# A change to a kernel

A Trainium2 kernel in raw Bass. Each change is traced through the code before it is run; then its result is given, and at the end why.

## The inputs

From the reference program:

~~~python
kernel_name = 'mk_adj_preln_d1_adj_r2_0b76ef'
_drawn_inputs = setup_inputs
def setup_inputs(seed: int=0):
    np.random.seed(seed)
    _w = jnp.asarray
    def _rec_inputs():
        import jax
        import jax.numpy as jnp
        _gk = jax.random.key(seed)
        x = -0.0005207 + 1.001 * jax.random.normal(jax.random.fold_in(_gk, 1), (4096, 128), jnp.float32)
        _w = (1.0 + jnp.arange(4096, dtype=jnp.float32)) ** (-0.5)
        _w = _w / _w.mean()
        _pij = jnp.clip(0.00195312 * _w[:, None] * _w[None, :], 0.0, 1.0)
        _a = jax.random.uniform(jax.random.fold_in(_gk, 2), (4096, 4096)) < _pij
        adj = _a.astype(jnp.int32)
        return (x, adj)
    x, adj = _rec_inputs()
    def _L0_gnn_setup():
        import jax, jax.numpy as jnp
        import numpy as np
        N, IN_DIM, OUT_DIM = (4096, 128, 128)
        NEG_INF = -1000000000.0
        key = jax.random.key(seed)
        k1, k2, k3, k4 = jax.random.split(key, 4)
        X = jax.random.normal(k1, (N, IN_DIM), dtype=jnp.float32)
        A = jax.random.randint(k2, (N, N), 0, 2).astype(jnp.int32)
        W_fc = jax.random.normal(k3, (IN_DIM, OUT_DIM), dtype=jnp.float32) * (1.0 / np.sqrt(IN_DIM))
        b_fc = jnp.zeros((OUT_DIM,), dtype=jnp.float32)
        w_att = jax.random.normal(k4, (2 * OUT_DIM,), dtype=jnp.float32) * (1.0 / np.sqrt(2 * OUT_DIM))
        b_att = jnp.zeros((), dtype=jnp.float32)
        return {'X': X, 'A': A, 'W_fc': W_fc, 'b_fc': b_fc, 'w_att': w_att, 'b_att': b_att}
    _L0_gnn_all = _L0_gnn_setup()
    _L0_gnn_in = {k: v for k, v in _L0_gnn_all.items() if k in ('W_fc', 'b_fc', 'w_att', 'b_att')}
    del _L0_gnn_all
    return {'x': x, 'adj': adj, 'L0_gnn_W_fc': _L0_gnn_in['W_fc'], 'L0_gnn_b_fc': _L0_gnn_in['b_fc'], 'L0_gnn_w_att': _L0_gnn_in['w_att'], 'L0_gnn_b_att': _L0_gnn_in['b_att']}
def setup_inputs(seed=0):
    import zlib
    import numpy as np
    out = dict(_drawn_inputs(seed))
    spreads = {'L0_gnn_b_fc': (0.0, 0.1)}
    factors = {}
    for name, (base, spread) in spreads.items():
        noise = np.random.default_rng([zlib.crc32(name.encode()), seed]).standard_normal(out[name].shape)
        drawn = base * np.exp(spread * noise) if base else spread * noise
        out[name] = jnp.asarray(drawn.astype(out[name].dtype))
    for name, factor in factors.items():
        out[name] = (out[name] * factor).astype(out[name].dtype)
    return out
~~~

## The kernel

This version passes the check below. Parts that the changes do not touch are left out, as marked.

~~~python
from contextlib import ExitStack
import concourse.bass as bass
from concourse import mybir
P = 128
BLOCK = 512
ALU = mybir.AluOpType
ACT = mybir.ActivationFunctionType
BF16 = mybir.dt.bfloat16
F32 = mybir.dt.float32
F32R = mybir.dt.float32r
I32 = mybir.dt.int32
AX_X = mybir.AxisListType.X
RMAX = bass.bass_isa.ReduceOp.max
# ... lines 14 to 26 stand in the diff
        step = 4 if width == 1 else 1
        out += [(g, t, step) for t in range(0, tiles, step)]
    return out
def gnn_kernel(nc, x, adj_0, adj_1, adj_2, adj, w_fc, w_fc_t, b_fc, w_att, a_att, b_att, out):
    N, D = x.shape
    T = N // P
# ... lines 33 to 38 stand in the diff
    COUNT = [sum(u[0] == g for u in UNITS) for g in range(len(GROUPS))]
    LAST = len(UNITS) - 1
    LAST_GROUP = len(GROUPS) - 1
    SPLITS = [(0, 1), (1, 2), (2, 4)] + [(t, t + PER) for t in range(PER, T, PER)]
    assert D == P and all(c % 2 == 0 for c in COUNT)
    def split_of(t):
        return next(i for i, (t0, t1) in enumerate(SPLITS) if t0 <= t < t1)
# ... lines 46 to 49 left out
    with ExitStack() as ctx:
        def sb(name, shape, dt):
            return ctx.enter_context(nc.sbuf_tensor(name, shape, dt))
        def sem(name):
            return ctx.enter_context(nc.semaphore(name))
        ring = sb("ring", [P, RING, 4 * BLOCK], I32)
        mask = sb("mask", [P, MASKS, 4 * BLOCK], F32R)
        mask_16 = mask[:].rearrange("p m n -> p (m n)").bitcast(BF16).rearrange("p (m n two) -> p m n two", m=MASKS, two=2)
        x_sb = sb("x_sb", [P, T, D], F32)
        relu = sb("relu", [P, T, D], F32)
        high = sb("high", [P, T, D], F32R)
        low = sb("low", [P, T, D], F32R)
        weighted = sb("weighted", [P, 2, PER * D], F32)
        high_bits = sb("high_bits", [P, 2, PER * D], I32)
        row_sum = weighted[:, 0, :].rearrange("p (t d) -> p t d", t=PER)
        ones_over_n = weighted[:, 1, 0:P]
        sums_T = sb("sums_T", [P, 4, BLOCK], F32)
        den_rows = sb("den_rows", [P, BLOCK], F32)
        w_cols = sb("w_cols", [P, T, 32], BF16)
        pick = sb("pick", [P, 4], F32)
        ones_col = sb("ones_col", [P, 1], F32)
        w_sb = sb("w_sb", [P, D], F32)
        w_T = sb("w_T", [P, D], F32)
        a_cols = sb("a_cols", [P, 2], F32)
# ... lines 74 to 83 stand in the diff
        neg_mean = sb("neg_mean", [P, T], F32)
        mean_diff = sb("mean_diff", [P, T], F32)
        var = sb("var", [P, T], F32)
        rstd = sb("rstd", [P, T], F32)
        minus_half_var = sb("minus_half_var", [P, T], F32)
        newton = sb("newton", [P, T], F32)
        seed = sb("seed", [P, T], I32)
        d_dot = sb("d_dot", [P, T], F32)
        d_raw = sb("d_raw", [P, T], F32)
# ... lines 93 to 109 stand in the diff
        wide = ring[:].rearrange("p r n -> p (r n)").rearrange("p (b j) -> p b j", j=N)
        gen_adj = wide[:, 0, :]
        gen_d = wide[:, 1, :].bitcast(F32)
        gen_score = wide[:, 2, :].bitcast(F32)
# ... lines 114 to 120 stand in the diff
        gen_inv_sum = sb("gen_inv_sum", [P, 1], F32)
        d_scratch = nc.dram_tensor("d_scratch", [P, T], F32)
# ... lines 123 to 130 stand in the diff
        ps_gen_sums = bank[:, 2, 0:P]
        ps_gen = bank[:, 3, 0:D]
# ... lines 133 to 144 stand in the diff
        v_in_psum = sem("v_in_psum")
        vector_chain = sem("vector_chain")
# ... lines 147 to 157 stand in the diff
        weighted_ready = sem("weighted_ready")
        high_bits_ready = sem("high_bits_ready")
        high_ready = sem("high_ready")
        low_ready = sem("low_ready")
        masks_ready = sem("masks_ready")
# ... lines 163 to 165 left out
        pairs_done = sem("pairs_done")
# ... lines 167 to 170 left out
        results_ready = sem("results_ready")
        last_results_ready = sem("last_results_ready")
        row_sum_ready = sem("row_sum_ready")
        mean_in_psum = sem("mean_in_psum")
        mean_wide_ready = sem("mean_wide_ready")
        mean_H_in_psum = sem("mean_H_in_psum")
        neg_min_ready = sem("neg_min_ready")
        neg_min_all_ready = sem("neg_min_all_ready")
        path_chosen = sem("path_chosen")
        out_stored = sem("out_stored")
# ... lines 181 to 187 left out
        gen_chain = sem("gen_chain")
# ... lines 189 to 195 left out
        gen_result_ready = sem("gen_result_ready")
        gen_out_stored = sem("gen_out_stored")
        x_v = x.rearrange("(p t) d -> p t d", p=P)
        out_v = out.rearrange("(p t) d -> p t d", p=P)
        adj_v = adj.rearrange("(p t) j -> p t j", p=P)
# ... lines 201 to 208 stand in the diff
                if n >= RING:
                    sp.wait_ge(masks_ready, n - RING + 1)
                if n < LAST:
                    cols = step * GROUPS[g][1] * BLOCK
                    sp.dma_start(ring[:, slot, 0:cols], adj_g[g][t0 // step]).then_inc(adj_landed[slot], 16)
                else:
# ... lines 215 to 220 stand in the diff
                sp.wait_ge(gen_d_ready, 1)
                sp.dma_start(d_scratch.ap(), d_logit[:]).then_inc(gen_d_stored, 16)
                sp.wait_ge(gen_d_stored, 16)
                sp.dma_start(gen_d, d_scratch.ap().rearrange("p t -> (p t)").partition_broadcast(P)).then_inc(gen_d_landed, 16)
                sp.wait_ge(out_stored, 16 * (BLOCKS - 1 + PER))
                with sp.Fori(0, T) as s:
                    sp.wait_ge(gen_tile_free, s + 1)
                    sp.dma_start(gen_adj, adj_v[:, bass.ds(s, 1), :].rearrange("p o j -> p (o j)")).then_inc(gen_rows_landed, 16)
                    sp.dma_start(gen_x[:], x_v[:, bass.ds(s, 1), :].rearrange("p o d -> p (o d)")).then_inc(gen_rows_landed, 16)
                    sp.wait_ge(gen_result_ready, s + 1)
                    sp.dma_start(out_v[:, bass.ds(s, 1), :].rearrange("p o d -> p (o d)"), gen_x[:]).then_inc(gen_out_stored, 16)
                    sp.wait_ge(gen_out_stored, s * 16 + 16)
                    sp.sem_inc(gen_tile_free, 1)
# ... lines 234 to 295 stand in the diff
                        act.wait_ge(products_done, b0)
                    nc.scalar.copy(sums_T[:, b, :], bank[:, b, :]).then_inc(sums_copied, 1)
                if g < LAST_GROUP:
                    act.wait_ge(pairs_done, pairs_before(g + 1))
# ... lines 300 to 306 stand in the diff
            act.wait_ge(out_stored, 16 * (BLOCKS - 1 + PER))
            act.wait_ge(path_chosen, 1)
            general = act.value_load(flag[0:1, 0:1], min_val=0, max_val=1)
            with act.If(general != 0):
                with act.Fori(0, T) as s:
                    act.wait_ge(gen_scores_ready, s + 1)
                    nc.scalar.activation(gen_prob, gen_score, ACT.Exp, bias=gen_neg_max[:],
                                         accum_out=gen_sum[:]).then_inc(gen_probs_ready, 1)
# ... lines 315 to 323 left out
        def _(dve):
            chain = [0]
            def link(ins):
                chain[0] += 1
                ins.then_inc(vector_chain, 1)
                dve.wait_ge(vector_chain, chain[0])
            def mask_unit(n):
                g, _, step = UNITS[n]
                cols = step * GROUPS[g][1] * BLOCK
                dve.wait_ge(adj_landed[n % RING], 16 * (n // RING + 1))
                if n >= MASKS:
# ... lines 335 to 344 stand in the diff
                dve.wait_ge(weighted_ready, u + 1)
                if u >= 2:
                    dve.wait_ge(high_ready, u - 1)
                nc.vector.tensor_scalar(high_bits[:, u % 2, 0:cols], weighted[:, u % 2, 0:cols].bitcast(I32), HIGH_BITS, None,
                                        ALU.bitwise_and).then_inc(high_bits_ready, 1)
                dve.wait_ge(high_bits_ready, u + 1)
                nc.vector.tensor_tensor(low[:, t0:t1, :].rearrange("p t d -> p (t d)"), weighted[:, u % 2, 0:cols],
                                        high_bits[:, u % 2, 0:cols].bitcast(F32), ALU.subtract).then_inc(low_ready, 1)
# ... lines 353 to 362 left out
            def result_of(g, b, done):
                b0, width = GROUPS[g]
                k = b0 + b
                for m in range(PER):
                    row = x_sb[:, k * PER + m, :]
                    col = slice(m * width + b, m * width + b + 1)
                    nc.vector.scalar_tensor_tensor(out=row, in0=mean_H[:], scalar=is_empty[:, col], in1=row,
                                                   op0=ALU.mult, op1=ALU.add).then_inc(vector_chain, 1)
                    chain[0] += 1
                dve.wait_ge(products_done, k + 1)
                dve.wait_ge(vector_chain, chain[0])
                for m in range(PER):
                    row = x_sb[:, k * PER + m, :]
                    col = slice(m * width + b, m * width + b + 1)
                    last = nc.vector.scalar_tensor_tensor(out=row, in0=bank[:, OUT_BANK + k % 2, m * D:(m + 1) * D],
                                                          scalar=inv_den[:, col], in1=row, op0=ALU.mult, op1=ALU.add)
                    if done is last_results_ready:
# ... lines 380 to 472 stand in the diff
                            t = local * PER + i
                            if local == 0:
                                last = nc.vector.tensor_scalar(row_sum[:, i, :], relu[:, t, :], rstd[:, t:t + 1], None, ALU.mult)
                            else:
                                last = nc.vector.scalar_tensor_tensor(out=row_sum[:, i, :], in0=relu[:, t, :], scalar=rstd[:, t:t + 1],
                                                                      in1=row_sum[:, i, :], op0=ALU.mult, op1=ALU.add)
                        link(last)
                    if local == CHUNKS:
# ... lines 481 to 483 left out
                        nc.vector.tensor_tensor(row_sum[:, 0, :], row_sum[:, 0, :], row_sum[:, 1, :], ALU.add).then_inc(row_sum_ready, 1)
                    if local == 12:
                        dve.wait_ge(mean_in_psum, 1)
                        nc.vector.tensor_copy(mean_wide[:], ps_mean).then_inc(mean_wide_ready, 1)
                    if local == 14:
                        dve.wait_ge(mean_H_in_psum, 1)
# ... lines 490 to 508 stand in the diff
            inverse_of(LAST_GROUP)
            result_of(LAST_GROUP, 0, last_results_ready)
            dve.wait_ge(path_chosen, 1)
            general = dve.value_load(flag[0:1, 0:1], min_val=0, max_val=1)
            with dve.If(general != 0):
# ... lines 514 to 519 left out
                for t in range(T):
                    last = nc.vector.scalar_tensor_tensor(out=low[:, t, :], in0=relu[:, t, :], scalar=1.0, in1=v_rows[:, 0, :],
                                                          op0=ALU.mult, op1=ALU.mult, accum_out=s_logit[:, t:t + 1])
                last.then_inc(gen_setup, 1)
                dve.wait_ge(gen_setup, 2)
                nc.vector.tensor_scalar(s_logit[:], s_logit[:], b_logits[:, 0:1], None, ALU.add).then_inc(gen_setup, 1)
                dve.wait_ge(gen_setup, 3)
                dve.wait_ge(gen_d_landed, 16)
# ... lines 528 to 534 stand in the diff
                                                   op0=ALU.is_gt, op1=ALU.mult).then_inc(gen_chain, 1)
                    dve.wait_ge(gen_chain, s * 6 + 2)
                    nc.vector.tensor_scalar(gen_score, gen_adj, 0.0, 1.0, ALU.is_gt, ALU.subtract).then_inc(gen_chain, 1)
                    dve.wait_ge(gen_chain, s * 6 + 3)
# ... lines 539 to 545 stand in the diff
                    dve.wait_ge(gen_chain, s * 6 + 6)
                    dve.wait_ge(gen_out_in_psum, s + 1)
                    nc.vector.scalar_tensor_tensor(out=gen_x[:], in0=ps_gen, scalar=gen_inv_sum[:], in1=gen_x[:],
                                                   op0=ALU.mult, op1=ALU.add).then_inc(gen_result_ready, 1)
            dve.end_ifs()
        @block.tensor
        def _(pe):
            pe.wait_ge(w_T_landed, 16)
# ... lines 554 to 564 stand in the diff
                if n < LAST:
                    pe.wait_ge(masks_ready, n + 1)
                for i in range(step):
                    t = t0 + i
                    if n == LAST:
# ... lines 570 to 580 left out
                    for b in range(width):
                        cols = slice((i * width + b) * BLOCK, (i * width + b + 1) * BLOCK)
                        last = nc.tensor.matmul(bank[:, b, :], low[:, t, :], mask[:, n % MASKS, cols],
                                                start=False, stop=(t == T - 1))
                        if t == T - 1:
                            last.then_inc(sums_done, 1)
            def denominators(first):
                g = UNITS[first][0]
# ... lines 589 to 596 stand in the diff
                        t = t0 + q // width
                        last = nc.tensor.matmul(bank[32 * q:32 * q + 32, DEN_BANK, :], w_cols[:, t, :],
                                                mask_16[:, n % MASKS, q * BLOCK:(q + 1) * BLOCK, 1],
                                                start=(n == FIRST[g]), stop=(n == FIRST[g] + COUNT[g] - 1),
                                                tile_position=(0, 32 * q))
# ... lines 602 to 613 left out
            def products(g, b):
# ... lines 615 to 618 left out
                for m in range(PER):
                    last = nc.tensor.matmul(bank[:, OUT_BANK + k % 2, m * D:(m + 1) * D],
                                            sums_T[:, b, m * P:(m + 1) * P], w_sb[:], start=True, stop=True)
                last.then_inc(products_done, 1)
            for n in range(0, LAST, 2):
                g = UNITS[n][0]
                sums(n)
# ... lines 626 to 647 stand in the diff
                        products(1, 2)
            products(LAST_GROUP, 0)
            den_columns(LAST_GROUP)
            pe.wait_ge(path_chosen, 1)
            general = pe.value_load(flag[0:1, 0:1], min_val=0, max_val=1)
# ... lines 653 to 675 left out
def kernel(x, adj, L0_gnn_W_fc, L0_gnn_b_fc, L0_gnn_w_att, L0_gnn_b_att):
# ... lines 677 to 681 left out
    a, b_att = np.asarray(L0_gnn_w_att), np.asarray(L0_gnn_b_att)
    n, d = x.shape
    tiles = n // P
    adj_t = adj.reshape(P, tiles, P, tiles).transpose(3, 2, 1, 0).reshape(tiles, P, n)
    parts = {}
    for g, (b0, width) in enumerate(GROUPS):
        step = 4 if width == 1 else 1
# ... lines 689 to 695 left out
    ins = [nc.dram_tensor(k, v.shape, mybir.dt.from_np(v.dtype), kind="ExternalInput").ap() for k, v in arrays.items()]
# ... lines 697 to 699 left out
~~~

## The check

Each version is built for the chip and then run in the instruction-level simulator with its race detector on. The run must end, and the outputs must be finite and agree with the reference within bounds. A version can fail by a data race, a semaphore race, a deadlock, NaN or inf, wrong values, a read of memory that it has not written, or a refusal by the build. The simulator fills memory that was never written with NaN and refuses most reads of bytes that still belong to an earlier tile.

## Change 1, to the kernel above

~~~diff
--- before.py
+++ after.py
@@ -14,13 +14,14 @@
 NEG_INF = -1.0e9
 EPS = 1.0e-5
 TINY = 1.0e-30
-MAX_SPREAD = 40.0
+MAX_SPREAD = 60.0
 LOWEST_SCORE = -9.0e8
 HALF_NORM = 5.7
 HIGH_BITS = -4096
 GROUPS = [(0, 4), (4, 3), (7, 1)]
 RING = 10
 MASKS = 4
+STAGES = [(0, 4), (4, 16), (16, 32)]
 def units_of(tiles):
     out = []
     for g, (_, width) in enumerate(GROUPS):
@@ -33,6 +34,7 @@
     BLOCKS = N // BLOCK
     PER = BLOCK // P
     CHUNKS = T // PER
+    STAGE_OF = [next(k for k, (t0, t1) in enumerate(STAGES) if t0 <= t < t1) for t in range(T)]
     adj_g = [adj_0, adj_1, adj_2]
     UNITS = units_of(T)
     FIRST = [min(n for n, u in enumerate(UNITS) if u[0] == g) for g in range(len(GROUPS))]
@@ -74,10 +76,13 @@
         a_wide = sb("a_wide", [P, 2, P], F32)
         v_rows = sb("v_rows", [P, 2, D], F32)
         product = sb("product", [P, D], F32)
-        b_row = sb("b_row", [P, D], F32)
-        a_row = sb("a_row", [P, 2, D], F32)
+        line = sb("line", [1, 3 * D + 1], F32)
+        lines = sb("lines", [P, 3 * D + 1], F32)
+        b_row = lines[:, 0:D]
+        a_row = lines[:, D:3 * D].rearrange("p (c d) -> p c d", c=2)
+        b_att_col = lines[:, 3 * D:3 * D + 1]
         ident = sb("ident", [P, P], F32)
-        minus_ones = sb("minus_ones", [1, P], F32)
+        ones_row = sb("ones_row", [1, P], F32)
         mean_wide = sb("mean_wide", [P, P], F32)
         mean_H = sb("mean_H", [P, D], F32)
         stats = sb("stats", [P, T, 6], F32)
@@ -93,17 +98,15 @@
         w_j = sb("w_j", [P, T], F32)
         w_rest = sb("w_rest", [P, T], F32)
         w_over_std = sb("w_over_std", [P, T], F32)
-        d_max = sb("d_max", [P, 1], F32)
-        d_top = sb("d_top", [1, 1], F32)
-        minus_D = sb("minus_D", [P, 1], F32)
+        dst_square = sb("dst_square", [P, 1], F32)
+        minus_bound = sb("minus_bound", [P, 1], F32)
         den = sb("den", [P, 16], F32)
         is_empty = sb("is_empty", [P, 16], F32)
         inv_den = sb("inv_den", [P, 16], F32)
         neg_min = sb("neg_min", [P, 1], F32)
         neg_min_all = sb("neg_min_all", [P, 1], F32)
-        ab_prod = sb("ab_prod", [P, 2, D], F32)
+        ab_prod = a_wide[:]
         b_logits = sb("b_logits", [P, 2], F32)
-        b_att_col = sb("b_att_col", [P, 1], F32)
         v_square = sb("v_square", [P, 1], F32)
         fits = sb("fits", [P, 2], F32)
         flag = sb("flag", [P, 1], I32)
@@ -114,7 +117,7 @@
         gen_prob = wide[:, 3, :].bitcast(F32)
         d_logit = sb("d_logit", [P, T], F32)
         s_logit = sb("s_logit", [P, T], F32)
-        gen_x = sb("gen_x", [P, D], F32)
+        gen_x = mean_wide
         gen_sums_T = sums_T[:, 0, 0:P]
         gen_neg_max = sb("gen_neg_max", [P, 1], F32)
         gen_sum = sb("gen_sum", [P, 1], F32)
@@ -123,8 +126,7 @@
         bank = ctx.enter_context(nc.psum_tensor("bank", [P, 8, BLOCK], F32))
         DEN_BANK, OUT_BANK, SMALL_BANK = 4, 5, 7
         ps_v = bank[:, 5, 0:2 * D]
-        ps_d_max = bank[0:1, 6, 0:P]
-        ps_minus_D = bank[:, 6, P:P + 1]
+        ps_lines = bank[:, 6, 0:3 * D + 1]
         ps_mean = bank[:, 7, P:2 * P]
         ps_mean_H = bank[:, 7, 2 * P:3 * P]
         ps_transposed = [bank[:, i, :] for i in range(2)]
@@ -133,12 +135,12 @@
         w_T_landed = sem("w_T_landed")
         a_cols_landed = sem("a_cols_landed")
         w_landed = sem("w_landed")
-        b_landed = sem("b_landed")
-        att_landed = sem("att_landed")
-        x_landed = [sem(f"x_landed{k}") for k in range(CHUNKS)]
+        line_landed = sem("line_landed")
+        x_landed = [sem(f"x_landed{k}") for k in range(len(STAGES))]
         adj_landed = [sem(f"adj_landed{c}") for c in range(RING)]
         last_landed = [sem(f"last_landed{i}") for i in range(4)]
         cleared = sem("cleared")
+        ones_ready = sem("ones_ready")
         pick_set = sem("pick_set")
         constants_ready = sem("constants_ready")
         a_wide_ready = sem("a_wide_ready")
@@ -147,11 +149,10 @@
         pool_chain = sem("pool_chain")
         means_ready = sem("means_ready")
         relu_ready = sem("relu_ready")
-        d_max_ready = sem("d_max_ready")
-        d_max_row_ready = sem("d_max_row_ready")
-        d_top_ready = sem("d_top_ready")
-        D_in_psum = sem("D_in_psum")
-        D_ready = sem("D_ready")
+        v_rows_ready = sem("v_rows_ready")
+        lines_in_psum = sem("lines_in_psum")
+        lines_ready = sem("lines_ready")
+        d_ready = sem("d_ready")
         w_ready = sem("w_ready")
         w_over_std_ready = sem("w_over_std_ready")
         w_cols_ready = sem("w_cols_ready")
@@ -201,8 +202,8 @@
         block = ctx.enter_context(nc.Block())
         @block.sync
         def _(sp):
-            for k in range(CHUNKS):
-                tiles = slice(k * PER, (k + 1) * PER)
+            for k in range(2):
+                tiles = slice(*STAGES[k])
                 sp.dma_start(x_sb[:, tiles, :], x_v[:, tiles, :]).then_inc(x_landed[k], 16)
             for n, (g, t0, step) in enumerate(UNITS):
                 slot = n % RING
@@ -215,6 +216,17 @@
                     for i in range(step):
                         cols = slice(i * BLOCK, (i + 1) * BLOCK)
                         sp.dma_start(ring[:, slot, cols], adj_g[g][t0 // step][:, cols]).then_inc(last_landed[i], 16)
+                if n == 2:
+                    tiles = slice(*STAGES[2])
+                    sp.dma_start(x_sb[:, tiles, :], x_v[:, tiles, :]).then_inc(x_landed[2], 16)
+            for k in range(BLOCKS - 1):
+                sp.wait_ge(results_ready, k + 1)
+                rows = slice(k * PER, (k + 1) * PER)
+                sp.dma_start(out_v[:, rows, :], x_sb[:, rows, :]).then_inc(out_stored, 16)
+            for m in range(1, PER, 2):
+                row = (BLOCKS - 1) * PER + m
+                sp.wait_ge(last_results_ready, m + 1)
+                sp.dma_start(out_v[:, row, :], x_sb[:, row, :]).then_inc(out_stored, 16)
             sp.wait_ge(path_chosen, 1)
             general = sp.value_load(flag[0:1, 0:1], min_val=0, max_val=1)
             with sp.If(general != 0):
@@ -234,62 +246,73 @@
             sp.end_ifs()
         @block.gpsimd
         def _(pool):
+            nc.gpsimd.memset(ones_row[:], 1.0).then_inc(ones_ready, 1)
             nc.gpsimd.memset(ident[:], 0.0).then_inc(cleared, 1)
             nc.gpsimd.memset(pick[:], 0.0).then_inc(cleared, 1)
             nc.gpsimd.memset(ones_col[:], 1.0).then_inc(cleared, 1)
-            nc.gpsimd.memset(minus_ones[:], -1.0).then_inc(cleared, 1)
             nc.gpsimd.memset(w_cols[:].rearrange("p t c -> p (t c)").bitcast(F32), 0.0).then_inc(cleared, 1)
-            pool.wait_ge(cleared, 5)
+            pool.wait_ge(a_cols_landed, 16)
+            nc.gpsimd.tensor_copy(a_wide[:], a_cols[:].unsqueeze(2).to_broadcast([P, 2, P])).then_inc(a_wide_ready, 1)
+            pool.wait_ge(a_wide_ready, 1)
+            pool.wait_ge(cleared, 4)
             for q in range(4):
                 nc.gpsimd.memset(pick[32 * q:32 * q + 32, q:q + 1], 1.0).then_inc(pick_set, 1)
             pool.wait_ge(pick_set, 4)
             nc.gpsimd.affine_select(out=ident[:], in_=ident[:], compare_op=ALU.not_equal, fill=1.0, base=0,
                                     pattern=[[-1, P]], channel_multiplier=1).then_inc(constants_ready, 1)
-            pool.wait_ge(w_ready, 1)
-            nc.gpsimd.tensor_copy(w_cols[:, :, 0], w_j[:]).then_inc(pool_chain, 1)
-            pool.wait_ge(pool_chain, 1)
-            nc.gpsimd.tensor_tensor(w_rest[:], w_j[:], w_cols[:, :, 0], ALU.subtract).then_inc(pool_chain, 1)
-            pool.wait_ge(pool_chain, 2)
-            nc.gpsimd.tensor_copy(w_cols[:, :, 1], w_rest[:]).then_inc(pool_chain, 1)
-            pool.wait_ge(pool_chain, 3)
-            nc.gpsimd.tensor_tensor(w_cols[:, :, 2], w_rest[:], w_cols[:, :, 1], ALU.subtract).then_inc(w_cols_ready, 1)
+            for k, (t0, t1) in enumerate(STAGES):
+                tiles = slice(t0, t1)
+                pool.wait_ge(w_ready, k + 1)
+                nc.gpsimd.tensor_copy(w_cols[:, tiles, 0], w_j[:, tiles]).then_inc(pool_chain, 1)
+                pool.wait_ge(pool_chain, 3 * k + 1)
+                nc.gpsimd.tensor_tensor(w_rest[:, tiles], w_j[:, tiles], w_cols[:, tiles, 0], ALU.subtract).then_inc(pool_chain, 1)
+                pool.wait_ge(pool_chain, 3 * k + 2)
+                nc.gpsimd.tensor_copy(w_cols[:, tiles, 1], w_rest[:, tiles]).then_inc(pool_chain, 1)
+                pool.wait_ge(pool_chain, 3 * k + 3)
+                nc.gpsimd.tensor_tensor(w_cols[:, tiles, 2], w_rest[:, tiles], w_cols[:, tiles, 1], ALU.subtract).then_inc(w_cols_ready, 1)
             pool.wait_ge(neg_min_ready, 1)
             nc.gpsimd.partition_all_reduce(neg_min_all[:], neg_min[:], P, RMAX).then_inc(neg_min_all_ready, 1)
         @block.scalar
         def _(act):
             act.dma_start(w_T[:], w_fc_t).then_inc(w_T_landed, 16)
             act.dma_start(a_cols[:], a_att).then_inc(a_cols_landed, 16)
+            act.dma_start(line[:, 0:D], b_fc.unsqueeze(0)).then_inc(line_landed, 16)
+            act.dma_start(line[:, D:3 * D], w_att.unsqueeze(0)).then_inc(line_landed, 16)
+            act.dma_start(line[:, 3 * D:3 * D + 1], b_att.unsqueeze(0)).then_inc(line_landed, 16)
             act.dma_start(w_sb[:], w_fc).then_inc(w_landed, 16)
-            act.dma_start(b_row[:], b_fc.partition_broadcast(P)).then_inc(b_landed, 16)
-            act.dma_start(a_row[:].rearrange("p c d -> p (c d)"), w_att.partition_broadcast(P)).then_inc(att_landed, 16)
-            act.dma_start(b_att_col[:], b_att.partition_broadcast(P)).then_inc(att_landed, 16)
-            for t in range(T):
-                if t % (2 * PER) == 0:
-                    act.wait_ge(means_ready, t // (2 * PER) + 1)
-                nc.scalar.activation(relu[:, t, :], x_sb[:, t, :], ACT.Relu, bias=neg_mean[:, t:t + 1]).then_inc(relu_ready, 1)
-            act.wait_ge(D_ready, 1)
-            nc.scalar.activation(w_j[:], d_raw[:], ACT.Exp, bias=minus_D[:]).then_inc(w_ready, 1)
-            act.wait_ge(w_over_std_ready, 1)
-            for u in range(len(SPLITS) + 1):
-                if u < len(SPLITS):
-                    t0, t1 = SPLITS[u]
-                    if u >= 2:
-                        act.wait_ge(low_ready, u - 1)
-                    for t in range(t0, t1):
-                        at = slice((t - t0) * D, (t - t0 + 1) * D)
-                        last = nc.scalar.activation(weighted[:, u % 2, at], relu[:, t, :], ACT.Copy, scale=w_over_std[:, t:t + 1])
-                    last.then_inc(weighted_ready, 1)
-                if u >= 1:
-                    t0, t1 = SPLITS[u - 1]
-                    act.wait_ge(high_bits_ready, u)
-                    nc.scalar.copy(high[:, t0:t1, :].rearrange("p t d -> p (t d)"),
-                                   high_bits[:, (u - 1) % 2, 0:(t1 - t0) * D].bitcast(F32)).then_inc(high_ready, 1)
+            def weigh(u):
+                t0, t1 = SPLITS[u]
+                if u >= 2:
+                    act.wait_ge(low_ready, u - 1)
+                for t in range(t0, t1):
+                    at = slice((t - t0) * D, (t - t0 + 1) * D)
+                    last = nc.scalar.activation(weighted[:, u % 2, at], relu[:, t, :], ACT.Copy, scale=w_over_std[:, t:t + 1])
+                last.then_inc(weighted_ready, 1)
+            def take_high(u):
+                t0, t1 = SPLITS[u]
+                act.wait_ge(high_bits_ready, u + 1)
+                nc.scalar.copy(high[:, t0:t1, :].rearrange("p t d -> p (t d)"),
+                               high_bits[:, u % 2, 0:(t1 - t0) * D].bitcast(F32)).then_inc(high_ready, 1)
+            for k, (t0, t1) in enumerate(STAGES):
+                act.wait_ge(means_ready, k + 1)
+                for t in range(t0, t1):
+                    nc.scalar.activation(relu[:, t, :], x_sb[:, t, :], ACT.Relu, bias=neg_mean[:, t:t + 1]).then_inc(relu_ready, 1)
+                if k == 0:
+                    act.wait_ge(v_in_psum, 1)
+                    nc.scalar.copy(v_rows[:].rearrange("p c d -> p (c d)"), ps_v).then_inc(v_rows_ready, 1)
+                act.wait_ge(d_ready, k + 1)
+                nc.scalar.activation(w_j[:, t0:t1], d_raw[:, t0:t1], ACT.Exp, bias=minus_bound[:]).then_inc(w_ready, 1)
+                act.wait_ge(w_over_std_ready, k + 1)
+                first, after = split_of(t0), split_of(t1 - 1) + 1
+                for u in range(first, after):
+                    weigh(u)
+                    if u > first:
+                        take_high(u - 1)
+                take_high(after - 1)
+                if k == 0:
+                    act.wait_ge(lines_in_psum, 1)
+                    nc.scalar.copy(lines[:], ps_lines).then_inc(lines_ready, 1)
             for g, (b0, width) in enumerate(GROUPS):
-                if g > 0:
-                    for k in range(b0 - GROUPS[g - 1][1], b0):
-                        act.wait_ge(results_ready, k + 1)
-                        rows = slice(k * PER, (k + 1) * PER)
-                        act.dma_start(out_v[:, rows, :], x_sb[:, rows, :]).then_inc(out_stored, 16)
                 for b in range(width):
                     act.wait_ge(sums_done, banks_before(g) + b + 1)
                     if g > 0:
@@ -300,7 +323,7 @@
                     if g > 0:
                         act.wait_ge(den_in_psum, g)
                     nc.scalar.copy(den_rows[:], bank[:, DEN_BANK, :]).then_inc(den_rows_ready, 1)
-            for m in range(PER):
+            for m in range(0, PER, 2):
                 row = (BLOCKS - 1) * PER + m
                 act.wait_ge(last_results_ready, m + 1)
                 act.dma_start(out_v[:, row, :], x_sb[:, row, :]).then_inc(out_stored, 16)
@@ -335,10 +358,71 @@
                     dve.wait_ge(pairs_done, (n - MASKS) // 2 + 1)
                 nc.vector.tensor_scalar(mask[:, n % MASKS, 0:cols], ring[:, n % RING, 0:cols], 0.0, None,
                                         ALU.is_gt).then_inc(masks_ready, 1)
-            def mask_quarter(i):
+            def mask_quarter(n, i):
                 cols = slice(i * BLOCK, (i + 1) * BLOCK)
-                dve.wait_ge(adj_landed[0], 16)
-                return nc.vector.tensor_scalar(mask[:, 0, cols], ring[:, 0, cols], 0.0, None, ALU.is_gt)
+                if i == 0:
+                    dve.wait_ge(adj_landed[n % RING], 16 * (n // RING + 1))
+                    if n >= MASKS:
+                        dve.wait_ge(pairs_done, (n - MASKS) // 2 + 1)
+                last = nc.vector.tensor_scalar(mask[:, n % MASKS, cols], ring[:, n % RING, cols], 0.0, None, ALU.is_gt)
+                if i == 3:
+                    last.then_inc(masks_ready, 1)
+            def stats_of(t):
+                if t in (STAGES[1][0], STAGES[2][0]):
+                    dve.wait_ge(x_landed[STAGE_OF[t]], 16)
+                return nc.vector.bn_stats(stats[:, t, :], x_sb[:, t, :])
+            def dot_of(t):
+                if t == 0:
+                    dve.wait_ge(v_rows_ready, 1)
+                dve.wait_ge(relu_ready, t + 1)
+                return nc.vector.scalar_tensor_tensor(out=low[:, t, :], in0=relu[:, t, :], scalar=1.0, in1=v_rows[:, 1, :],
+                                                      op0=ALU.mult, op1=ALU.mult, accum_out=d_dot[:, t:t + 1])
+            def moments(k, last_stats):
+                tiles = slice(*STAGES[k])
+                link(last_stats)
+                nc.vector.tensor_tensor(mean_diff[:, tiles], stats[:, tiles, 4], stats[:, tiles, 1], ALU.subtract)
+                nc.vector.tensor_tensor(var[:, tiles], stats[:, tiles, 2], stats[:, tiles, 5], ALU.add)
+                link(nc.vector.tensor_tensor(neg_mean[:, tiles], stats[:, tiles, 4], stats[:, tiles, 1], ALU.add))
+                nc.vector.scalar_tensor_tensor(out=mean_diff[:, tiles], in0=mean_diff[:, tiles], scalar=0.25, in1=mean_diff[:, tiles],
+                                               op0=ALU.mult, op1=ALU.mult)
+                nc.vector.tensor_scalar(var[:, tiles], var[:, tiles], 1.0 / D, EPS, ALU.mult, ALU.add)
+                link(nc.vector.tensor_scalar(neg_mean[:, tiles], neg_mean[:, tiles], -0.5, None, ALU.mult))
+                dve.sem_inc(means_ready, 1)
+                link(nc.vector.tensor_tensor(var[:, tiles], var[:, tiles], mean_diff[:, tiles], ALU.add))
+                nc.vector.tensor_scalar(minus_half_var[:, tiles], var[:, tiles], -0.5, None, ALU.mult)
+                link(nc.vector.tensor_scalar(seed[:, tiles], var[:, tiles].bitcast(I32), 1, None, ALU.logical_shift_right))
+                link(nc.vector.tensor_scalar(rstd[:, tiles].bitcast(I32), seed[:, tiles], -1.0, float(0x5F3759DF), ALU.mult, ALU.add))
+                for i in range(9):
+                    if i % 3 == 0:
+                        step = nc.vector.tensor_tensor(newton[:, tiles], rstd[:, tiles], rstd[:, tiles], ALU.mult)
+                    elif i % 3 == 1:
+                        step = nc.vector.tensor_tensor(newton[:, tiles], newton[:, tiles], minus_half_var[:, tiles], ALU.mult)
+                    else:
+                        step = nc.vector.scalar_tensor_tensor(out=rstd[:, tiles], in0=newton[:, tiles], scalar=1.5, in1=rstd[:, tiles],
+                                                              op0=ALU.add, op1=ALU.mult)
+                    chain[0] += 1
+                    step.then_inc(vector_chain, 1)
+                    if k == 0 and i < 6:
+                        stats_of(STAGES[1][0] + i)
+                    elif k == 0 and i == 6:
+                        dve.wait_ge(v_rows_ready, 1)
+                        nc.vector.scalar_tensor_tensor(out=product[:], in0=v_rows[:, 1, :], scalar=0.0, in1=v_rows[:, 1, :],
+                                                       op0=ALU.max, op1=ALU.mult, accum_out=dst_square[:])
+                    elif k == 0:
+                        dot_of(i - 7)
+                    elif k == 1 and i < 8:
+                        mask_quarter(2 + i // 4, i % 4)
+                    elif k == 2 and i < 8:
+                        mask_quarter(9 + i // 4, i % 4)
+                    dve.wait_ge(vector_chain, chain[0])
+            def scores(k, last_dot):
+                tiles = slice(*STAGES[k])
+                link(last_dot)
+                nc.vector.tensor_tensor(d_raw[:, tiles], d_dot[:, tiles], rstd[:, tiles], ALU.mult).then_inc(d_ready, 1)
+            def row_weights(k):
+                tiles = slice(*STAGES[k])
+                dve.wait_ge(w_ready, k + 1)
+                nc.vector.tensor_tensor(w_over_std[:, tiles], w_j[:, tiles], rstd[:, tiles], ALU.mult).then_inc(w_over_std_ready, 1)
             def split(u):
                 t0, t1 = SPLITS[u]
                 cols = (t1 - t0) * D
@@ -380,93 +464,68 @@
                         last.then_inc(done, 1)
                 if done is results_ready:
                     last.then_inc(done, 1)
-            for k in range(CHUNKS):
-                dve.wait_ge(x_landed[k], 16)
-                for t in range(k * PER, (k + 1) * PER):
-                    last = nc.vector.bn_stats(stats[:, t, :], x_sb[:, t, :])
-                if k % 2 == 1:
-                    link(last)
-                    tiles = slice((k - 1) * PER, (k + 1) * PER)
-                    link(nc.vector.tensor_tensor(neg_mean[:, tiles], stats[:, tiles, 4], stats[:, tiles, 1], ALU.add))
-                    link(nc.vector.tensor_scalar(neg_mean[:, tiles], neg_mean[:, tiles], -0.5, None, ALU.mult))
-                    dve.sem_inc(means_ready, 1)
-                if k == 1:
-                    dve.wait_ge(a_cols_landed, 16)
-                    nc.vector.tensor_copy(a_wide[:], a_cols[:].unsqueeze(2).to_broadcast([P, 2, P])).then_inc(a_wide_ready, 1)
-            link(nc.vector.tensor_tensor(mean_diff[:], stats[:, :, 4], stats[:, :, 1], ALU.subtract))
-            link(nc.vector.tensor_tensor(var[:], stats[:, :, 2], stats[:, :, 5], ALU.add))
-            link(nc.vector.scalar_tensor_tensor(out=mean_diff[:], in0=mean_diff[:], scalar=0.25, in1=mean_diff[:],
-                                                op0=ALU.mult, op1=ALU.mult))
-            link(nc.vector.tensor_scalar(var[:], var[:], 1.0 / D, EPS, ALU.mult, ALU.add))
-            link(nc.vector.tensor_tensor(var[:], var[:], mean_diff[:], ALU.add))
-            link(nc.vector.tensor_scalar(seed[:], var[:].bitcast(I32), 1, None, ALU.logical_shift_right))
-            link(nc.vector.tensor_scalar(rstd[:].bitcast(I32), seed[:], -1.0, float(0x5F3759DF),
-                                         ALU.mult, ALU.add))
-            link(nc.vector.tensor_scalar(minus_half_var[:], var[:], -0.5, None, ALU.mult))
-            for i in range(3):
-                link(nc.vector.tensor_tensor(newton[:], rstd[:], rstd[:], ALU.mult))
-                link(nc.vector.tensor_tensor(newton[:], newton[:], minus_half_var[:], ALU.mult))
-                link(nc.vector.scalar_tensor_tensor(out=rstd[:], in0=newton[:], scalar=1.5, in1=rstd[:],
-                                                    op0=ALU.add, op1=ALU.mult))
-            dve.wait_ge(v_in_psum, 1)
-            link(nc.vector.tensor_copy(v_rows[:].rearrange("p c d -> p (c d)"), ps_v))
-            for t in range(T):
-                dve.wait_ge(relu_ready, t + 1)
-                last = nc.vector.scalar_tensor_tensor(out=low[:, t, :], in0=relu[:, t, :], scalar=1.0, in1=v_rows[:, 1, :],
-                                                      op0=ALU.mult, op1=ALU.mult, accum_out=d_dot[:, t:t + 1])
-            link(last)
-            link(nc.vector.tensor_tensor(d_raw[:], d_dot[:], rstd[:], ALU.mult))
-            nc.vector.reduce_max(d_max[:], d_raw[:], AX_X).then_inc(d_max_ready, 1)
-            mask_quarter(0)
-            dve.wait_ge(d_max_row_ready, 1)
-            nc.vector.reduce_max(d_top[:], ps_d_max, AX_X).then_inc(d_top_ready, 1)
-            mask_quarter(1)
-            dve.wait_ge(D_in_psum, 1)
-            nc.vector.tensor_copy(minus_D[:], ps_minus_D).then_inc(D_ready, 1)
-            mask_quarter(2)
-            dve.wait_ge(w_ready, 1)
-            nc.vector.tensor_tensor(w_over_std[:], w_j[:], rstd[:], ALU.mult).then_inc(w_over_std_ready, 1)
-            mask_quarter(3).then_inc(masks_ready, 1)
+            dve.wait_ge(x_landed[0], 16)
+            for t in range(0, 4):
+                last = stats_of(t)
+            moments(0, last)
+            nc.vector.tensor_scalar(minus_bound[:], dst_square[:], -HALF_NORM, -HALF_NORM, ALU.mult, ALU.add)
+            for t in range(2, 4):
+                last = dot_of(t)
+            scores(0, last)
+            mask_quarter(0, 0)
+            row_weights(0)
+            for i in range(1, 4):
+                mask_quarter(0, i)
             split(0)
             split(1)
             mask_unit(1)
+            for t in range(10, 16):
+                last = stats_of(t)
             split(2)
-            mask_unit(2)
+            moments(1, last)
+            for t in range(4, 16):
+                last = dot_of(t)
+            scores(1, last)
+            mask_unit(4)
+            row_weights(1)
             split(3)
-            mask_unit(3)
-            for n in range(MASKS, LAST):
+            mask_unit(5)
+            split(4)
+            mask_unit(6)
+            split(5)
+            for n in range(7, 9):
+                mask_unit(n)
+                for t in range(16 + 8 * (n - 7), 24 + 8 * (n - 7)):
+                    last = stats_of(t)
+            moments(2, last)
+            for n in range(11, 15):
+                mask_unit(n)
+                for t in range(16 + 4 * (n - 11), 20 + 4 * (n - 11)):
+                    last = dot_of(t)
+            scores(2, last)
+            mask_unit(15)
+            row_weights(2)
+            for u in range(6, 10):
+                split(u)
+                mask_unit(10 + u)
+            for n in range(20, LAST):
                 g = UNITS[n][0]
                 local = n - FIRST[g]
                 mask_unit(n)
-                if n < len(SPLITS):
-                    split(n)
-                if n == 11:
+                if n == 20:
                     nc.vector.tensor_reduce(neg_min[:], d_raw[:], AX_X, ALU.min, negate=True).then_inc(neg_min_ready, 1)
-                if n == 12:
-                    dve.wait_ge(att_landed, 32)
-                    dve.wait_ge(b_landed, 16)
+                if n == 21:
+                    dve.wait_ge(lines_ready, 1)
                     for i in range(2):
-                        last = nc.vector.tensor_tensor(ab_prod[:, i, :], a_row[:, i, :], b_row[:], ALU.mult)
+                        last = nc.vector.tensor_tensor(ab_prod[:, i, :], a_row[:, i, :], b_row, ALU.mult)
                     link(last)
-                    link(nc.vector.tensor_reduce(b_logits[:], ab_prod[:], AX_X, ALU.add))
-                if n == 13:
+                    link(nc.vector.tensor_reduce(b_logits[:], ab_prod, AX_X, ALU.add))
+                if n == 22:
                     link(nc.vector.tensor_tensor(product[:], v_rows[:, 0, :], v_rows[:, 0, :], ALU.mult))
                     link(nc.vector.tensor_reduce(v_square[:], product[:], AX_X, ALU.add))
-                if n in range(14, 14 + CHUNKS):
-                    rows = x_sb[:, (n - 14) * PER:(n - 13) * PER, :]
-                    link(nc.vector.tensor_tensor(rows, rows, b_row[:].unsqueeze(1).to_broadcast([P, PER, D]), ALU.add))
-                if n == 25:
-                    dve.wait_ge(neg_min_all_ready, 1)
-                    link(nc.vector.tensor_scalar(fits[:, 0:1], neg_min_all[:], minus_D[:], MAX_SPREAD,
-                                                 ALU.subtract, ALU.is_le))
-                    link(nc.vector.tensor_tensor(fits[:, 1:2], b_logits[:, 0:1], b_logits[:, 1:2], ALU.add))
-                    link(nc.vector.tensor_scalar(fits[:, 1:2], fits[:, 1:2], b_att_col[:], neg_min_all[:],
-                                                 ALU.add, ALU.subtract))
-                    link(nc.vector.tensor_scalar(v_square[:], v_square[:], -HALF_NORM, -HALF_NORM, ALU.mult, ALU.add))
-                    link(nc.vector.tensor_tensor(fits[:, 1:2], fits[:, 1:2], v_square[:], ALU.add))
-                    link(nc.vector.scalar_tensor_tensor(out=fits[:, 0:1], in0=fits[:, 1:2], scalar=LOWEST_SCORE,
-                                                        in1=fits[:, 0:1], op0=ALU.is_ge, op1=ALU.mult))
-                    nc.vector.tensor_scalar(flag[:], fits[:, 0:1], 0.0, None, ALU.is_equal).then_inc(path_chosen, 1)
+                if n in range(23, 23 + CHUNKS):
+                    rows = x_sb[:, (n - 23) * PER:(n - 22) * PER, :]
+                    link(nc.vector.tensor_tensor(rows, rows, b_row.unsqueeze(1).to_broadcast([P, PER, D]), ALU.add))
                 if g == 1:
                     if local < CHUNKS:
                         for i in range(PER):
@@ -490,19 +549,29 @@
                         link(nc.vector.tensor_copy(mean_H[:], ps_mean_H))
                     if local in (16, 18, 20, 22):
                         result_of(0, (local - 16) // 2, results_ready)
+                    if local == 26:
+                        dve.wait_ge(neg_min_all_ready, 1)
+                        link(nc.vector.tensor_scalar(fits[:, 0:1], neg_min_all[:], minus_bound[:], MAX_SPREAD,
+                                                     ALU.subtract, ALU.is_le))
+                        link(nc.vector.tensor_tensor(fits[:, 1:2], b_logits[:, 0:1], b_logits[:, 1:2], ALU.add))
+                        link(nc.vector.tensor_scalar(fits[:, 1:2], fits[:, 1:2], b_att_col, neg_min_all[:],
+                                                     ALU.add, ALU.subtract))
+                        link(nc.vector.tensor_scalar(v_square[:], v_square[:], -HALF_NORM, -HALF_NORM, ALU.mult, ALU.add))
+                        link(nc.vector.tensor_tensor(fits[:, 1:2], fits[:, 1:2], v_square[:], ALU.add))
+                        link(nc.vector.scalar_tensor_tensor(out=fits[:, 0:1], in0=fits[:, 1:2], scalar=LOWEST_SCORE,
+                                                            in1=fits[:, 0:1], op0=ALU.is_ge, op1=ALU.mult))
+                        nc.vector.tensor_scalar(flag[:], fits[:, 0:1], 0.0, None, ALU.is_equal).then_inc(path_chosen, 1)
                 if g == 2:
-                    if local == 4:
+                    if local == 3:
                         inverse_of(1)
-                    if local == 6:
-                        result_of(1, 0, results_ready)
-                        result_of(1, 1, results_ready)
+                    if local in (4, 5, 6):
+                        result_of(1, local - 4, results_ready)
             dve.wait_ge(pairs_done, (LAST - MASKS) // 2 + 1)
             for i in range(PER):
                 cols = slice(i * BLOCK, (i + 1) * BLOCK)
                 dve.wait_ge(last_landed[i], 16)
                 nc.vector.tensor_scalar(mask[:, LAST % MASKS, cols], ring[:, LAST % RING, cols], 0.0, None,
                                         ALU.is_gt).then_inc(last_masks_ready, 1)
-            result_of(1, 2, results_ready)
             dve.wait_ge(pairs_done, (LAST + 1) // 2)
             dve.wait_ge(den_in_psum, LAST_GROUP)
             nc.vector.tensor_copy(den_rows[:], bank[:, DEN_BANK, :]).then_inc(den_rows_ready, 1)
@@ -528,7 +597,7 @@
                 dve.sem_inc(gen_tile_free, 1)
                 with dve.Fori(0, T) as s:
                     dve.wait_ge(gen_rows_landed, s * 32 + 32)
-                    nc.vector.tensor_scalar(gen_score, gen_d, s_logit[:, bass.ds(s, 1)], b_att_col[:],
+                    nc.vector.tensor_scalar(gen_score, gen_d, s_logit[:, bass.ds(s, 1)], b_att_col,
                                             ALU.add, ALU.add).then_inc(gen_chain, 1)
                     dve.wait_ge(gen_chain, s * 6 + 1)
                     nc.vector.scalar_tensor_tensor(out=gen_prob, in0=gen_adj, scalar=0.0, in1=gen_score,
@@ -539,7 +608,7 @@
                     nc.vector.scalar_tensor_tensor(out=gen_score, in0=gen_score, scalar=-NEG_INF, in1=gen_prob,
                                                    op0=ALU.mult, op1=ALU.add).then_inc(gen_chain, 1)
                     dve.wait_ge(gen_chain, s * 6 + 4)
-                    nc.vector.tensor_tensor(gen_x[:], gen_x[:], b_row[:], ALU.add).then_inc(gen_chain, 1)
+                    nc.vector.tensor_tensor(gen_x[:], gen_x[:], b_row, ALU.add).then_inc(gen_chain, 1)
                     nc.vector.tensor_reduce(gen_neg_max[:], gen_score, AX_X, ALU.max, negate=True).then_inc(gen_scores_ready, 1)
                     dve.wait_ge(gen_probs_ready, s + 1)
                     nc.vector.reciprocal(gen_inv_sum[:], gen_sum[:]).then_inc(gen_chain, 1)
@@ -554,11 +623,9 @@
             pe.wait_ge(a_wide_ready, 1)
             nc.tensor.matmul(ps_v[:, 0:D], a_wide[:, 0, :], w_T[:], start=True, stop=True)
             nc.tensor.matmul(ps_v[:, D:2 * D], a_wide[:, 1, :], w_T[:], start=True, stop=True).then_inc(v_in_psum, 1)
-            pe.wait_ge(constants_ready, 1)
-            pe.wait_ge(d_max_ready, 1)
-            nc.tensor.transpose(ps_d_max, d_max[:], ident[:]).then_inc(d_max_row_ready, 1)
-            pe.wait_ge(d_top_ready, 1)
-            nc.tensor.matmul(ps_minus_D, minus_ones[:], d_top[:], start=True, stop=True).then_inc(D_in_psum, 1)
+            pe.wait_ge(ones_ready, 1)
+            pe.wait_ge(line_landed, 48)
+            nc.tensor.matmul(ps_lines, ones_row[:], line[:], start=True, stop=True).then_inc(lines_in_psum, 1)
             def sums(n):
                 g, t0, step = UNITS[n]
                 width = GROUPS[g][1]
@@ -589,8 +656,10 @@
                 width = GROUPS[g][1]
                 if first == FIRST[g] and g > 0:
                     pe.wait_ge(den_rows_ready, g)
+                if g == 0:
+                    pe.wait_ge(w_cols_ready, STAGE_OF[UNITS[first][1]] + 1)
                 if first == 0:
-                    pe.wait_ge(w_cols_ready, 1)
+                    pe.wait_ge(lines_ready, 1)
                 for n in (first, first + 1):
                     _, t0, step = UNITS[n]
                     for q in range(width * step):
@@ -626,22 +695,22 @@
                 sums(n + 1)
                 denominators(n)
                 local = n - FIRST[g]
-                if g == 1 and local == 8:
-                    pe.wait_ge(row_sum_ready, 1)
-                    nc.tensor.matmul(ps_mean, row_sum[:, 0, :], ones_over_n, start=True, stop=True).then_inc(mean_in_psum, 1)
-                if g == 1 and local == 10:
-                    pe.wait_ge(mean_wide_ready, 1)
-                    nc.tensor.matmul(ps_mean_H, mean_wide[:], w_sb[:], start=True, stop=True).then_inc(mean_H_in_psum, 1)
                 if g == 1:
                     if local == 0:
+                        pe.wait_ge(constants_ready, 1)
                         pe.wait_ge(w_landed, 16)
                         den_columns(0)
+                    if local == 8:
+                        pe.wait_ge(row_sum_ready, 1)
+                        nc.tensor.matmul(ps_mean, row_sum[:, 0, :], ones_over_n, start=True, stop=True).then_inc(mean_in_psum, 1)
+                    if local == 10:
+                        pe.wait_ge(mean_wide_ready, 1)
+                        nc.tensor.matmul(ps_mean_H, mean_wide[:], w_sb[:], start=True, stop=True).then_inc(mean_H_in_psum, 1)
                     if local in (12, 14, 16, 18):
                         products(0, (local - 12) // 2)
                 if g == 2:
                     if local == 0:
                         den_columns(1)
-                    if local == 2:
                         products(1, 0)
                         products(1, 1)
                     if local == 4:
~~~

### Trace

1. Hunks in order.
- Constants: MAX_SPREAD 60, new STAGES (0,4),(4,16),(16,32), and STAGE_OF.
- SBUF: `line`, `lines` with views b_row, a_row, b_att_col. `ones_row` replaces `minus_ones`. `dst_square` and `minus_bound` replace d_max, d_top, minus_D. `ab_prod` aliases a_wide, `gen_x` aliases mean_wide.
- PSUM: `ps_lines` in bank 6, columns 0..384.
- Semaphores: line_landed, three x_landed, ones_ready, v_rows_ready, lines_in_psum, lines_ready, d_ready.
- SP: x in three DMAs, output stores after the unit loop.
- Pool: writes a_wide, w_cols in three stages.
- ACT: v_rows copy, staged relu/exp/weigh/take_high, lines copy, even last rows.
- DVE: staged statistics, Newton steps, dots, masks and splits. Bias work at n=20..30, flag at local 26, results of group 1 at local 4,5,6.
- PE: lines matmul, staged w_cols wait, constants wait at group 1, products(1,0..1) at local 0.

2. Sizes. T=32, BLOCKS=8, PER=4. Units: 32+32+8=72, LAST=71, FIRST=0,32,64. SPLITS has 10 entries: (0,1),(1,2),(2,4),(4,8)...(28,32). Bytes removed per partition: 512+1024+512+1024+512 and four of 4 = 3600. Added: 1540+1540+512+8 = 3600. Padded to 32 bytes, both sides are 3712. Space does not grow.

3. Lines path. Three DMAs share line_landed and PE waits for 48, the full sum, so partial increments cannot satisfy it. `ones_ready` covers ones_row. The matmul has K=1 and 385 fp32 columns, 1540 bytes, inside one 2 KiB bank. ACT may read PSUM. Could products write bank 6 (k=1) during that copy? PE waits `lines_ready` in denominators(0), long before products. Bank 5's v_rows copy is earlier on ACT, which is strict FIFO, so the same wait covers products(0,0).

4. a_wide. Pool waits a_cols_landed, writes SBUF only, then raises a_wide_ready, and PE waits for it. DVE overwrites it as ab_prod at n=21. PE's reads finish before v_in_psum, ACT waits that and raises v_rows_ready, and DVE waited for that in moments(0). This closes.

5. moments(0). stats_of(0..3) follow x_landed[0]; the last carries the chain increment. In each unlinked group the linked instruction is issued last, and DVE is strict FIFO, so mean_diff, var and minus_half_var are complete at their next reads. Newton: i=0..5 run stats_of(4..9), with x_landed[1] awaited at t=4. i=6 writes dst_square; i=7,8 run dot_of(0), dot_of(1). Does minus_bound read a stale dst_square? The Newton op of i=7 is issued after it and its chain value is awaited, so it has landed. ACT reads minus_bound after d_ready, raised by a later DVE op.

6. Can moments(0) deadlock? v_rows_ready needs means_ready 1 (raised before the Newton loop), relu 0..3 and v_in_psum, which needs only DMAs and Pool. No cycle.

7. moments(1): `last` is stats_of(15), issued before split(2), and the increment is attached to it; all of 4..15 are done when it fires. moments(2): n=7 gives 16..23, n=8 gives 24..31; x_landed[2] is issued by SP after unit 2 without waiting on masks. d_raw: scores(2) has no link after its write, yet the reduce at n=20 reads it. row_weights(2) waits w_ready 3, which ACT raises after d_ready 3, so the write is ordered.

8. ACT stages. k=0: splits 0..2: weigh 0, weigh 1, take_high 0, weigh 2 (low_ready 1), take_high 1, take_high 2. DVE: split 0, split 1, unit 1, stats, split 2 (weighted_ready 3, high_ready 1). Then the lines copy. k=1: splits 3..5, weigh 3 waits low_ready 2. k=2: splits 6..9, weigh 6 waits low_ready 5, already reached. The two-deep weighted and high_bits reuse keeps its waits. dot_of writes low[t] before split writes it, and PE sees that tile only after its split.

9. Mask order: 0,1, then 2,3 in moments(1), 4..8, 9,10 in moments(2), 11..15, 16..19 through `10 + u`, then 20..70. masks_ready therefore counts in unit order, including SP's ring reuse. Trips: unit 4 needs pairs_done 1, hence splits 0,1, w_cols stage 1 and lines_ready; all precede it. Unit 8 needs 3: pair (4,5), split 3 and w_cols_ready 2, done. Unit 10 needs 4: pair (6,7), split 3. Its slot 0 waits adj_landed[0]>=32. Unit 14 needs 6: pair (10,11), split 4. Unit 18 needs 8: pair (14,15), split 5. Unit 20 needs 9: pair (16,17), split 6 and w_cols_ready 3. No cycle.

10. Pool w_cols. Chain values are 3 per stage: waits 1,2,3; 4,5,6; 7,8,9, matching the increments. Each dependent Pool op has a wait. PE waits STAGE_OF+1 with pairs never straddling 4 or 16; later Pool writes hit other tiles. The zero fill precedes through cleared 4.

11. Constants. pick, ident and ones_col now reach PE at group 1 local 0, before den_columns(0), where `pe.wait_ge(constants_ready, 1)` stands. The body of den_columns is left out.

12. Bias and flag. lines_ready is waited at n=21, additions to x_sb run n=23..30, and result_of(0) starts at n=48. The relu reads of x_sb ended before dot_of(31). Flag inputs are linked; path_chosen comes at n=58.

13. Tail. PE n=64: den_columns(1), products k=4,5; results for k=2,3 were finished by n=54. DVE n=67: mask first, then inverse_of(1), so PE is not starved of masks 66,67. n=68: result k=4. PE n=68: products k=6 needs masks up to 69. DVE n=70 waits pairs_done 34, then result k=6. The exact waits in products are left out, but either order can progress. out_stored: 7+2 on SP, 2 on ACT = 11, matching 16*(BLOCKS-1+PER). ACT loses its results waits; sums_T reuse keeps `act.wait_ge(products_done, b0)`.

14. Values. The relu part is nonnegative with norm at most about 11.3, so d <= 11.3|v+| <= 5.7(1+|v+|^2): the bound holds. Here |v+|^2 is near 0.25, the bound near 7, weights near e^-7, far above TINY; the spread is about 10, under 60. A common factor cancels in the division. The fast path stays chosen; gen_x's alias is idle.

15. Weighing: no fault was found. The riskiest new access is PE and DVE reuse of bank 6 and a_wide under the new views, closed by `pe.wait_ge(lines_ready, 1)` and `dve.wait_ge(v_rows_ready, 1)`. Residual doubt lies in the left-out bodies of products, den_columns and inverse_of. The forecast is a pass.

Verdict before the run: it passes the check (chance of passing: 85 in 100).

### Result

The version passed the check. It also gave the right result on a Trainium2 chip.

## Why change 1 passed

A near version failed with a data race:

~~~text
RaceCondition: Single-core race (core 0)
READ(ring) without proper synchronization with prior op WRITE(ring) that updates adj_landed0 to 32, but this READ only waited on adj_landed0 >= 16. The prior op is SDMA packets on HWDGE queue of SP (qSPDynamicHW) engines 0,1,2,3,4,5,6,7,8,9,10,11,12,13,14,15 (#13 on engine 0).
Prior Instruction I-66 :  SP DMACopy wait:S[masks_ready]>=1 out=[dt.int32@ring_set:[[20480, 128], [1, 2048]]] in=[dt.int32@adj_0_set+2621440:[[2048, 128], [1, 2048]]] queue=qSPDynamicHW mode=Copy oob_is_err=True cce_op=AluOpType.bypass single_packet=False ant_dge_precooked=True  update:S[adj_landed0]+=16
[cut]
~~~

From that version to this one:

~~~diff
--- before.py
+++ after.py
@@ -362,5 +362,5 @@
                 cols = slice(i * BLOCK, (i + 1) * BLOCK)
                 if i == 0:
-                    dve.wait_ge(adj_landed[n % RING], 16)
+                    dve.wait_ge(adj_landed[n % RING], 16 * (n // RING + 1))
                     if n >= MASKS:
                         dve.wait_ge(pairs_done, (n - MASKS) // 2 + 1)
~~~

The easiest place to break is the widened `mask_quarter`. In the first kernel it served unit 0 only, so `dve.wait_ge(adj_landed[0], 16)` was exact: slot 0 had received one load. `moments(2)` now calls it with `9 + i // 4`, that is units 9 and 10. With RING=10, unit 10 reuses slot 0. SP issues that load after `sp.wait_ge(masks_ready, n - RING + 1)`, which is 1, and it raises `adj_landed[0]` from 16 to 32.

`dve.wait_ge(adj_landed[n % RING], 16 * (n // RING + 1))` asks for 32 at unit 10 and 16 at units 0, 2, 3 and 9, whose slots are on their first load. The near version asked for 16 in every call of `mask_quarter`; at unit 10 that is a value unit 0's load had already supplied. Its message names that pair: the write waiting on `masks_ready>=1`, source offset 2621440 = 10 * 128 * 2048, updating `adj_landed0` to 32, against a read that waited for 16. The `pairs_done` wait at unit 10 orders the reuse of `mask`, not the arrival of the ring data.

The deciding rule is that, where all loads of a slot raise one semaphore, the wait on it must count every load of the slot up to the one being read. It follows from the code and the message; the DMA page adds that only the full 16 per DMA means the data has landed.

The trace in hindsight. The forecast was right. Step 9 decided it: "Its slot 0 waits adj_landed[0]>=32" is exactly the count that the near version lacks.

Step 13 rested partly on the left-out waits in `products`, and step 11 on the left-out body of `den_columns`; step 15 said so. The pass settles those doubts for the simulated fast path, and the chip run gave the right result there too. The general path behind `general != 0`, including `gen_x = mean_wide`, was not run by these inputs if step 14's estimate holds. Step 15 ranked the bank 6 and `a_wide` reuse as riskiest, while the near run shows the ring wait was at least as exposed.

To carry over. When a helper written for one fixed unit is extended to later units of a ring, recompute its semaphore target for the first unit that reuses a slot: where all loads of a slot raise one semaphore, the count must include every earlier load of that slot plus the one being read.
